# Reordering of the fill schedule (second hidden layer, q projection) and a new source for the high half of the mid-block transposed activations

A Trainium2 kernel in raw Bass, reviewed for correctness before it was run.

## The reference

~~~python
import numpy as np
import jax
import jax.numpy as jnp
def _softmax(x, axis=-1):
    return jax.nn.softmax(x, axis=axis)
def _gelu(x):
    return jax.nn.gelu(x, approximate=True)
def _silu(x):
    return jax.nn.silu(x)
def _sigmoid(x):
    return jax.nn.sigmoid(x)
def _layernorm(x, axis=-1, eps=1e-05):
    m = jnp.mean(x, axis=axis, keepdims=True)
    v = jnp.var(x, axis=axis, keepdims=True)
    return (x - m) / jnp.sqrt(v + eps)
def _scatter_add(tgt, idx, src, axis=0):
    return tgt.at[idx].add(src)
def _segment_sum(src, seg, n):
    return jax.ops.segment_sum(src, seg, n)
kernel_name = 'mk_sandwich_d1_jaxref_r8_aa481d'
def setup_inputs(seed: int=0):
    np.random.seed(seed)
    _w = jnp.asarray
    def _L0_attn_setup():
        import jax, jax.numpy as jnp
        import numpy as np
        B, N, C = (2, 256, 128)
        H = 16
        D = C // H
        key = jax.random.key(seed)
        ks = jax.random.split(key, 5)
        s = 0.02
        return {'x': jax.random.normal(ks[0], (B, N, C), dtype=jnp.float32), 'qkv_w': jax.random.normal(ks[1], (C, 3 * C), dtype=jnp.float32) * s, 'qkv_b': jax.random.normal(ks[2], (3 * C,), dtype=jnp.float32) * s, 'proj_w': jax.random.normal(ks[3], (C, C), dtype=jnp.float32) * s, 'proj_b': jax.random.normal(ks[4], (C,), dtype=jnp.float32) * s}
    _L0_attn_in = _L0_attn_setup()
    def _L0_ffn_setup():
        import jax, jax.numpy as jnp
        import numpy as np
        D_IN, D_HID = (128, 512)
        def _ternary(key, shape):
            return jax.random.randint(key, shape, -1, 2).astype(jnp.float32)
        def _tlin(x, w, s):
            return jnp.einsum('bsi,oi->bso', x, w) * s
        key = jax.random.key(seed)
        ks = jax.random.split(key, 12)
        inv = lambda fan: 1.0 / np.sqrt(fan).astype(np.float32)
        return {'x': jax.random.normal(ks[0], (4, 256, D_IN), dtype=jnp.float32), 'w1_w': _ternary(ks[1], (D_HID, D_IN)), 'w1_s': jax.random.uniform(ks[2], (D_HID,), dtype=jnp.float32) * inv(D_IN), 'w2_w': _ternary(ks[3], (D_HID, D_IN)), 'w2_s': jax.random.uniform(ks[4], (D_HID,), dtype=jnp.float32) * inv(D_IN), 'h1_w': _ternary(ks[5], (D_HID, D_HID)), 'h1_s': jax.random.uniform(ks[6], (D_HID,), dtype=jnp.float32) * inv(D_HID), 'h2_w': _ternary(ks[7], (D_HID, D_HID)), 'h2_s': jax.random.uniform(ks[8], (D_HID,), dtype=jnp.float32) * inv(D_HID), 'w3_w': _ternary(ks[9], (D_IN, D_HID)), 'w3_s': jax.random.uniform(ks[10], (D_IN,), dtype=jnp.float32) * inv(D_HID)}
    _L0_ffn_in = _L0_ffn_setup()
    _d = {'L0_attn_x': _L0_attn_in['x'], 'L0_attn_qkv_w': _L0_attn_in['qkv_w'], 'L0_attn_qkv_b': _L0_attn_in['qkv_b'], 'L0_attn_proj_w': _L0_attn_in['proj_w'], 'L0_attn_proj_b': _L0_attn_in['proj_b'], 'L0_ffn_w1_w': _L0_ffn_in['w1_w'], 'L0_ffn_w1_s': _L0_ffn_in['w1_s'], 'L0_ffn_w2_w': _L0_ffn_in['w2_w'], 'L0_ffn_w2_s': _L0_ffn_in['w2_s'], 'L0_ffn_h1_w': _L0_ffn_in['h1_w'], 'L0_ffn_h1_s': _L0_ffn_in['h1_s'], 'L0_ffn_h2_w': _L0_ffn_in['h2_w'], 'L0_ffn_h2_s': _L0_ffn_in['h2_s'], 'L0_ffn_w3_w': _L0_ffn_in['w3_w'], 'L0_ffn_w3_s': _L0_ffn_in['w3_s']}
    _x0 = _d['L0_attn_x']
    _d['L0_attn_x'] = jax.random.normal(jax.random.fold_in(jax.random.key(seed), 1), (16, 512, 128), dtype=_x0.dtype)
    del _x0
    return _d
def reference(L0_attn_x, L0_attn_qkv_w, L0_attn_qkv_b, L0_attn_proj_w, L0_attn_proj_b, L0_ffn_w1_w, L0_ffn_w1_s, L0_ffn_w2_w, L0_ffn_w2_s, L0_ffn_h1_w, L0_ffn_h1_s, L0_ffn_h2_w, L0_ffn_h2_s, L0_ffn_w3_w, L0_ffn_w3_s):
    def _L0_attn_ref(x, qkv_w, qkv_b, proj_w, proj_b):
        import jax, jax.numpy as jnp
        import numpy as np
        B, N, C = (2, 256, 128)
        H = 16
        D = C // H
        b, n, c = x.shape
        scale = (c // H) ** (-0.5)
        qkv = x @ qkv_w + qkv_b
        qkv = qkv.reshape(b, n, 3, H, D)
        q, k, v = jnp.moveaxis(qkv, 2, 0)
        attn = jnp.einsum('bnhd,bmhd->bhnm', q, k) * scale
        attn = jax.nn.softmax(attn, axis=-1)
        out = jnp.einsum('bhnm,bmhd->bnhd', attn, v).reshape(b, n, c)
        out = out @ proj_w + proj_b
        return out
    def _L0_ffn_ref(x, w1_w, w1_s, w2_w, w2_s, h1_w, h1_s, h2_w, h2_s, w3_w, w3_s):
        import jax, jax.numpy as jnp
        import numpy as np
        D_IN, D_HID = (128, 512)
        def _ternary(key, shape):
            return jax.random.randint(key, shape, -1, 2).astype(jnp.float32)
        def _tlin(x, w, s):
            return jnp.einsum('bsi,oi->bso', x, w) * s
        h = jax.nn.silu(_tlin(x, w1_w, w1_s)) * _tlin(x, w2_w, w2_s)
        h = jax.nn.gelu(_tlin(h, h1_w, h1_s), approximate=False)
        h = jax.nn.gelu(_tlin(h, h2_w, h2_s), approximate=False)
        return _tlin(h, w3_w, w3_s)
    x = L0_attn_x
    x = x + _layernorm(_L0_attn_ref(_layernorm(x, axis=-1), L0_attn_qkv_w, L0_attn_qkv_b, L0_attn_proj_w, L0_attn_proj_b), axis=-1)
    x = x + _layernorm(_L0_ffn_ref(_layernorm(x, axis=-1), L0_ffn_w1_w, L0_ffn_w1_s, L0_ffn_w2_w, L0_ffn_w2_s, L0_ffn_h1_w, L0_ffn_h1_s, L0_ffn_h2_w, L0_ffn_h2_s, L0_ffn_w3_w, L0_ffn_w3_s), axis=-1)
    return x
_drawn_inputs = setup_inputs
def setup_inputs(seed=0):
    import zlib
    import numpy as np
    out = dict(_drawn_inputs(seed))
    spreads = {}
    factors = {}
    for name, (base, spread) in spreads.items():
        noise = np.random.default_rng([zlib.crc32(name.encode()), seed]).standard_normal(out[name].shape)
        drawn = base * np.exp(spread * noise) if base else spread * noise
        out[name] = jnp.asarray(drawn.astype(out[name].dtype))
    for name, factor in factors.items():
        out[name] = (out[name] * factor).astype(out[name].dtype)
    return out
~~~

## The kernel before

This version passed the check below.

Parts that the change does not touch are left out, as marked.

~~~python
import concourse.bass as bass
from concourse import mybir
from contextlib import ExitStack
F32 = mybir.dt.float32
F32R = mybir.dt.float32r
ALU = mybir.AluOpType
ACT = mybir.ActivationFunctionType
AX = mybir.AxisListType
B, N, C, H = 16, 512, 128, 16
D = C // H
P = 128
NT = N // P
G = H // 4
HID = 512
HC = HID // P
QROWS = 3 * 4 * D
MROWS = 8
QUARTERS = 4 * G
LEAD = 6
SCALE = float(D) ** -0.5
EPS = 1e-5
LN_IN, LN_POST, LN_MID, LN_OUT = range(4)
FILLS = (
    [("w3", -3, "act", 1), ("w3T", -3, "dve", 1), ("h2_0", -2, "act", 0), ("xT", 1, "act", 1), ("q", 1, "act", 1),
     ("max1", 0, "act", 1), ("h2_1", -2, "act", 0), ("proj", -1, "act", 1), ("projT", -1, "dve", 1), ("h2_2", -2, "act", 0),
     ("h2_3", -2, "act", 0), ("k", 1, "act", 0), ("v", 1, "dve", 1), ("max2", 0, "act", 1), ("x2T", -1, "act", 0)]
    + [(f"{n}{o}", -1, e, bank) for o in range(HC) for n, e, bank in (("gate", "act", 1), ("up", "dve", 0))]
    + [("max3", 0, "act", 1), ("h1_0", -1, "act", 0), ("h1_1", -1, "act", 0), ("max0", 1, "act", 1),
       ("h1_2", -1, "act", 0), ("h1_3", -1, "act", 0)]
)
H2_STEPS = [(0, 4, 4), (1, 8, 4), (2, 12, 8), (3, 20, 4)]
H1_STEPS = [(0, 44, 4), (1, 48, 4), (2, 52, 8), (3, 60, 4)]
MAX_TURNED = {11: 1, 29: 2, 43: 3, 59: 4}
ORDER = [f[0] for f in FILLS]
STEADY = 4
def sT_bank(u):
    return u % 3 if u < 53 else 0 if u == 53 else (u - 1) % 3
def valid(j):
    return not isinstance(j, int) or 0 <= j < B
def fills_before(b, engine=None):
    if isinstance(b, int):
        return sum(valid(c + off) for c in range(-1, b) for _, off, e, _ in FILLS if engine in (None, e))
    each = sum(engine in (None, e) for _, _, e, _ in FILLS)
    return b * each + (fills_before(STEADY, engine) - STEADY * each)
def fill_count(b, name, engine=None):
    upto = FILLS[:ORDER.index(name) + 1]
    return fills_before(b, engine) + sum(valid(b + off) for _, off, e, _ in upto if engine in (None, e))
def bank_of(name):
    return FILLS[ORDER.index(name)][3]
def fill_engine(name):
    return FILLS[ORDER.index(name)][2]
def bank_user_before(b, name):
    at = ORDER.index(name)
    for n, off, _, _ in reversed(FILLS[:at]):
        if bank_of(n) == bank_of(name) and valid(b + off):
            return b, n
    if isinstance(b, int) and b <= -1:
        return None
    for n, off, _, _ in reversed(FILLS):
        if bank_of(n) == bank_of(name) and valid(b - 1 + off):
            return b - 1, n
    return None
# ... lines 63 to 65 left out
def build(nc, x, qkv_w, qkv_b, proj_w, proj_b, w1_w, w1_s, w2_w, w2_s, h1_w, h1_s, h2_w, h2_s, w3_w, w3_s, out):
    ctx = ExitStack()
    with ctx:
        def sb(name, shape, dt=F32):
            return ctx.enter_context(nc.sbuf_tensor(name, shape, dt))
        def sem(name):
            return ctx.enter_context(nc.semaphore(name))
# ... lines 73 to 86 left out
        h2T = sb("h2T", [P, 2, HC, HID], F32R)
        w3T = sb("w3T", [P, 2, 1, HID], F32R)
        qkvp = sb("qkvp", [P, 2, 4 * C], F32R)
        qk_bias = sb("qk_bias", [P, 2])
# ... lines 91 to 102 left out
        y_out = sb("y_out", [P, NT, C])
        turned = sb("turned", [P, N])
        xT = sb("xT", [P, 2, N], F32R)
        x2T = xT
        q_split = sb("q_split", [P, 3, N], F32R)
        k_split = sb("k_split", [P, 3, N], F32R)
# ... lines 109 to 116 left out
        proj_out = o_chan[:, 1, :]
        ffn_out = turned
        stats = [sb(f"stats{n}", [P, NT, 6]) for n in range(4)]
        mean_var = [sb(f"mean_var{n}", [P, NT, 2]) for n in range(4)]
        rstd = [sb(f"rstd{n}", [P, NT]) for n in range(4)]
        minus_half = sb("minus_half", [P, NT])
        sT_ps = ctx.enter_context(nc.psum_tensor("sT_ps", [P, 3, N], F32))
        s_ps = ctx.enter_context(nc.psum_tensor("s_ps", [P, 2, N], F32))
        o_ps = ctx.enter_context(nc.psum_tensor("o_ps", [P, N], F32))
        fill_ps = ctx.enter_context(nc.psum_tensor("fill_ps", [P, 2, N], F32))
# ... lines 127 to 143 left out
        pv_done = sem("pv_done")
        fill_done = sem("fill_done")
        exp_done = sem("exp_done")
        emptied = {"act": sem("emptied_act"), "dve": sem("emptied_dve")}
        tanh_done = sem("tanh_done")
        gelu_done = sem("gelu_done")
# ... lines 150 to 163 left out
        xT_split = sem("xT_split")
        x2_hi_done = sem("x2_hi_done")
        x2T_split = sem("x2T_split")
        q_hi_done = sem("q_hi_done")
# ... lines 168 to 182 left out
        def turned_weights():
            yield [pre[:, 0, P * o:P * o + P] for o in range(HC)], w1T, 0
            yield [pre[:, 1, P * o:P * o + P] for o in range(HC)], w2T, 0
            yield [pre[:, 2, P * k:P * k + P] for k in range(HC)], w3T, 0
            for src, dst in ((gated, h1T), (acts, h2T)):
                for k in range(HC):
                    yield [src[:, o, P * k:P * k + P] for o in range(HC)], dst, k
        TURNED = 3 + 2 * HC
        WEIGHT_STEP = 46
        block = ctx.enter_context(nc.Block())
        counted = {eng.engine: [eng.alloc_register(f"counted{n}") for n in range(1 + G)]
                   for eng in (nc.sync, nc.vector, nc.gpsimd)}
        def wait_apart(eng, *counts):
            ready = []
# ... lines 197 to 216 left out
        def _(sp):
# ... lines 218 to 244 left out
            def move_o(j, g):
                if not valid(j):
                    return
                wait_apart(sp, (o_emptied, 4 * j + g + 1), (o_scaled, j),
                           *([(emptied["act"], fill_count(j, "x2T", "act"))] if valid(j - 1) else []))
                for i in range(4):
                    h = 4 * g + i
                    sp.dma_start(o_chan[D * h:D * h + D], o_group[32 * i:32 * i + 2 * D, :]).then_inc(o_moved, 16)
            def body(b):
                move_kq(b, 3)
                move_o(b - 1, 3)
                if valid(b + 2) and (not isinstance(b, int) or b + 2 >= 1):
                    wait_apart(sp, (emptied["act"], fill_count(b, "xT", "act")))
                    sp.dma_start(x_in[:], xr[b + 2]).then_inc(x_in_loaded, 16)
                if valid(b):
# ... lines 260 to 272 left out
        def _(pe):
# ... lines 274 to 277 left out
            def turn_weights(n, blocks):
                if n == 0:
                    pe.wait_ge(rows_loaded, 16 * 5)
                    for task in ("max3", "k"):
                        wait(pe, emptied["act"], fill_count(0, task, "act"))
                if n >= 2:
                    pe.wait_ge(w_lo, n)
                for c, src in enumerate(blocks):
                    last = nc.tensor.transpose(fill_ps[:, n % 2, P * c:P * c + P], src, ident[:])
                last.then_inc(wT_turned, 1)
            def begin(b, name):
                before = bank_user_before(b, name)
                if before:
                    e = fill_engine(before[1])
                    wait(pe, emptied[e], fill_count(*before, e))
                return fill_ps[:, bank_of(name), :]
            def split_product(bank, pairs, part=(0, 1)):
                terms = [(w, xs, u, v) for w, xs in pairs for u, v in ((0, 0), (1, 0), (0, 1))]
                n = len(terms)
                for a in range(part[0] * n // part[1], (part[0] + 1) * n // part[1]):
                    w, xs, u, v = terms[a]
                    last = nc.tensor.matmul(bank, w(u), xs(v), start=(a == 0), stop=(a == n - 1))
                return last
            def hidden(b, layer, w, src, plan, u):
                o, start, steps = next(c for c in plan if c[1] <= u < c[1] + c[2])
                name = f"{layer}_{o}"
                bank = begin(b, name) if u == start else fill_ps[:, bank_of(name), :]
                last = split_product(bank, [(lambda u, k=k: w[:, u, k, P * o:P * o + P], lambda v, k=k: src[:, v, k, :])
                                            for k in range(HC)], (u - start, steps))
                if u == start + steps - 1:
                    last.then_inc(fill_done, 1)
            def turn(b, name, src):
                bank = begin(b, name)
                for k in range(NT):
                    last = nc.tensor.transpose(bank[:, P * k:P * k + P], src(k), ident[:])
                last.then_inc(fill_done, 1)
            def fill(b, u):
                if isinstance(b, int) and b == 0 and WEIGHT_STEP <= u < WEIGHT_STEP + TURNED:
                    turn_weights(u - WEIGHT_STEP, list(turned_weights())[u - WEIGHT_STEP][0])
                if isinstance(b, int) and b == 0 and u == 59:
                    pe.wait_ge(w_lo, TURNED + 1)
                if u == 6 and valid(b - 3):
                    wait(pe, emptied["act"], fill_count(b, "w3", "act"))
                    turn(b, "w3T", lambda k: ffn_out[:, P * k:P * k + P])
                if u == 8 and valid(b + 1):
                    wait(pe, normed[LN_IN], 4 * (b + 2))
                    turn(b, "xT", lambda k: x_in[:, k, :])
                if u in (10, 24) and valid(b + 1):
                    wait(pe, xT_split, b + 2)
                    a = u // 24
                    split_product(begin(b, "qk"[a]), [(lambda u: qkvp[:, u, C * a:C * a + C], lambda v: xT[:, v, :])]).then_inc(fill_done, 1)
                if u in MAX_TURNED:
                    g = MAX_TURNED[u]
                    if valid(b + g // 4):
                        wait(pe, max_split_done, 4 * b + g + 1)
                        bank = begin(b, f"max{g % 4}")
                        for k in range(NT):
                            last = nc.tensor.transpose(bank[0:MROWS, P * k:P * k + P], max_split[:, g % 2, k, :], ident[:])
                        last.then_inc(fill_done, 1)
                if u == 16 and valid(b - 1):
                    wait(pe, oT_split, b)
                    split_product(begin(b, "proj"), [(lambda u: qkvp[:, u, 3 * C:4 * C], lambda v: oT[:, v, :])]).then_inc(fill_done, 1)
                if u == 18 and valid(b - 1):
                    wait(pe, emptied["act"], fill_count(b, "proj", "act"))
                    turn(b, "projT", lambda k: proj_out[:, P * k:P * k + P])
                if 4 <= u < 24 and valid(b - 2):
                    if u < 8:
                        wait(pe, *((hid_lo_dve, 3 * (b - 2) + u - 2) if u < 6 else (hid_lo_pool, 5 * (b - 2) + u - 2)))
                    hidden(b, "h2", h2T, hid_a, H2_STEPS, u)
                if 24 <= u < 28 and valid(b + 1):
                    k = u - 24
                    bank = begin(b, "v") if k == 0 else fill_ps[:, bank_of("v"), :]
                    last = split_product(bank[:, P * k:P * k + P],
                                         [(lambda u: xT[:, u, P * k:P * k + P], lambda v: qkvp[:, v, 2 * C:3 * C])])
                    if k == NT - 1:
                        last.then_inc(fill_done, 1)
                if u == 32 and valid(b - 1):
                    wait(pe, normed[LN_MID], 4 * b)
                    turn(b, "x2T", lambda k: mid_norm[:, k, :])
                if 35 <= u < 43 and valid(b - 1):
                    o = (u - 35) // 2
                    wait(pe, x2T_split, b)
                    name, w = (("up", w2T), ("gate", w1T))[u % 2]
                    split_product(begin(b, f"{name}{o}"), [(lambda u: w[:, u, 0, P * o:P * o + P], lambda v: x2T[:, v, :])]).then_inc(fill_done, 1)
                if u >= 44 and valid(b - 1):
                    if u < 47:
# ... lines 364 to 367 left out
                if u < 4 and valid(b - 3):
                    if u == 0:
                        wait(pe, last_lo_done, 2 * (b - 2))
                        begin(b, "w3")
                    last = split_product(fill_ps[:, bank_of("w3"), :], [(lambda u, k=k: w3T[:, u, 0, P * k:P * k + P],
                                                                         lambda v, k=k: hid_b[:, v, k, :]) for k in range(HC)],
                                         (u, 4))
                    if u == 3:
                        last.then_inc(fill_done, 1)
            def transposed_scores(b, t, i):
                g, kt, h, n = t // 4, t % 4, t // 4 * 4 + i, 64 * b + 4 * t + i
                if kt == 0 and i == 0:
                    at = (b - 1, "max0") if g == 0 else (b, f"max{g}")
                    wait(pe, emptied["act"], fill_count(*at, "act"))
                u = 4 * t + i
                wait(pe, exp_done, n + 1 - {53: 2, 54: 4, 55: 2, 56: 4}.get(u, 3))
# ... lines 384 to 412 left out
                        fill(b, 4 * t + i)
                    outputs(b - 1 if t == 0 else b, (t - 1) % QUARTERS)
            iterations(pe, body)
        @block.scalar
        def _(act):
            act.wait_ge(small_loaded, 16 * 8)
            def empty(b, name, dst, src=None, rows=P, **kw):
                act.wait_ge(fill_done, fill_count(b, name))
                src = fill_ps[0:rows, bank_of(name), :]
                nc.scalar.activation(dst, src, ACT.Identity, **kw).then_inc(emptied["act"], 1)
            def gelu(last):
                act.wait_ge(emptied["act"], last)
                for half in (slice(0, 2), slice(2, 4)):
                    nc.scalar.activation(acts[:, half, :], pre[:, half, :], ACT.Gelu).then_inc(gelu_done, 1)
            def empty_h2(b, o):
                empty(b, f"h2_{o}", pre[:, o, :], scale=sh2[:, o:o + 1])
            def empty_maxima(b, g):
                empty(b, f"max{g}", q_rows[QROWS:QROWS + MROWS, g, :], rows=MROWS)
            def other(b, u):
                if u == 0 and valid(b - 2):
                    if valid(b - 3):
                        wait(act, last_lo_done, 2 * (b - 2))
                    gelu(fill_count(b - 1, "h1_3", "act"))
                if u == 3 and valid(b - 3):
                    wait(act, x2T_split, min(b - 1, B) if isinstance(b, int) else b - 1)
                    empty(b, "w3", ffn_out[:], scale=s3[:, 0:1])
                if u == 7 and valid(b - 2):
                    empty_h2(b, 0)
                if u == 8 and valid(b + 1):
                    wait(act, x2T_split, b - 1)
                    empty(b, "xT", turned[:])
                if u == 10 and valid(b + 1):
                    wait(act, xT_split, b + 2)
                    empty(b, "q", turned[:], bias=qk_bias[:, 0:1])
                if u in MAX_TURNED:
                    g = MAX_TURNED[u]
                    if valid(b + g // 4):
                        empty_maxima(b, g % 4)
                if u == 16 and valid(b - 1):
                    empty(b, "proj", proj_out[:], bias=proj_bias[:, 0:1])
                if u in (11, 19, 23) and valid(b - 2):
                    empty_h2(b, {11: 1, 19: 2, 23: 3}[u])
                if u == 20 and valid(b - 2):
                    wait(act, x_mid_done, b - 1)
                    wait(act, out_added, b - 2)
                    nc.scalar.activation(x_kept[:], x_mid[:], ACT.Identity).then_inc(x_mid_kept, 1)
                if u == 24 and valid(b - 2):
                    gelu(fill_count(b, "h2_3", "act"))
                if u == 25 and valid(b + 1):
                    wait(act, q_split_done, b + 2)
                    empty(b, "k", turned[:], bias=qk_bias[:, 1:2])
                if u == 32 and valid(b - 1):
                    wait(act, k_split_done, min(b + 2, B) if isinstance(b, int) else b + 2)
                    empty(b, "x2T", turned[:])
                if u in (35, 37, 39, 41) and valid(b - 1):
                    o = (u - 35) // 2
                    empty(b, f"gate{o}", pre[:, o, :], scale=s1[:, o:o + 1])
                if u in (37, 39, 41, 43) and valid(b - 1):
                    o = (u - 37) // 2
                    act.wait_ge(emptied["act"], fill_count(b, f"gate{o}", "act"))
                    act.wait_ge(emptied["dve"], fill_count(b, f"up{o}", "dve"))
                    nc.scalar.activation(pre[:, o, :], pre[:, o, :], ACT.Tanh, scale=0.5).then_inc(tanh_done, 1)
                if u in (44, 45, 46, 48) and valid(b - 2):
                    k = min(u - 44, 3)
                    if k % 2 == 0:
                        wait(act, gelu_done, 4 * (b - 2) + 3 + k // 2)
                    nc.scalar.activation(hid_b[:, 0, k, :], acts[:, k, :], ACT.Identity).then_inc(last_hi_done, 1)
                if u in (47, 51, 59, 63) and valid(b - 1):
                    o = (47, 51, 59, 63).index(u)
                    empty(b, f"h1_{o}", pre[:, o, :], scale=sh1[:, o:o + 1])
            def body(b):
                for t in range(QUARTERS):
                    for i in range(4):
# ... lines 486 to 493 left out
            iterations(act, body)
        @block.vector
        def _(dve):
            nc.vector.memset(k_rows[:, 0:H // 2, :].bitcast(F32), 0.0).then_inc(zeros_dve, 1)
            nc.vector.memset(o_ps[:], 0.0).then_inc(zeros_dve, 1)
            dve.wait_ge(qkvp_loaded, 16 * 2)
            nc.vector.tensor_copy(qkvp[:, 0, :], pre[:, 3, :]).then_inc(w_hi, 1)
            dve.wait_ge(w_hi, 1)
            nc.vector.tensor_tensor(qkvp[:, 1, :], pre[:, 3, :], qkvp[:, 0, :].bitcast(F32), ALU.subtract).then_inc(w_lo, 1)
            def split_weights(n, dst, k):
                dve.wait_ge(wT_turned, n + 1)
                nc.vector.tensor_copy(dst[:, 0, k, :], fill_ps[:, n % 2, :]).then_inc(w_hi, 1)
                dve.wait_ge(w_hi, n + 2)
                nc.vector.tensor_tensor(dst[:, 1, k, :], fill_ps[:, n % 2, :], dst[:, 0, k, :].bitcast(F32), ALU.subtract).then_inc(w_lo, 1)
            def take_stats(ln, src, tiles=range(NT)):
                for k in tiles:
                    nc.vector.bn_stats(stats[ln][:, k, :], src[:, k, :]).then_inc(stats_done[ln], 1)
            def aggregate(ln, j):
                wait_apart(dve, (stats_done[ln], 4 * (j + 1)))
                for k in range(NT):
                    nc.vector.bn_aggr(mean_var[ln][:, k, :], stats[ln][:, k, :]).then_inc(mean_done[ln], 1)
            def normalise(ln, j, dst, src, tiles=range(NT)):
                dve.wait_ge(rstd_done[ln], j + 1)
                for k in tiles:
                    nc.vector.tensor_scalar(dst[:, k, :], src[:, k, :], mean_var[ln][:, k, 0:1], rstd[ln][:, k:k + 1],
                                            ALU.subtract, ALU.mult).then_inc(normed[ln], 1)
            def tokens(a):
# ... lines 521 to 523 left out
            def empty_o(j, g):
# ... lines 525 to 527 left out
                wait(dve, o_moved, 64 * (4 * j + g))
                nc.vector.tensor_copy(o_group[:], o_ps[:]).then_inc(o_emptied, 1)
            def split_hi(dst, src, part):
                nc.vector.tensor_copy(dst[:, 0, part, :], src[:, part, :]).then_inc(hid_hi_done, 1)
            def split_lo(dst, src, part):
                nc.vector.tensor_tensor(dst[:, 1, part, :], src[:, part, :], dst[:, 0, part, :].bitcast(F32), ALU.subtract).then_inc(hid_lo_dve, 1)
            def other(b, u):
                if isinstance(b, int) and b == 0 and WEIGHT_STEP <= u < WEIGHT_STEP + TURNED:
# ... lines 536 to 540 left out
                if u == 3 and valid(b - 2):
                    dve.wait_ge(hid_hi_done, 6 * (b - 2) + 5)
                    split_lo(hid_a, acts, slice(0, 1))
                    wait_apart(dve, (gelu_done, 4 * (b - 2) + 2))
                    split_hi(hid_a, acts, slice(2, 4))
                    split_lo(hid_a, acts, slice(1, 2))
                if u == 7 and valid(b - 3):
                    dve.wait_ge(fill_done, fill_count(b, "w3T"))
                    wait(dve, out_stored, 16 * (b - 3))
                    nc.vector.tensor_copy(y_out[:], tokens_of_bank("w3T")).then_inc(emptied["dve"], 1)
                if u == 4:
                    empty_o(b - 1, 3)
                if u in (20, 37, 52):
                    empty_o(b, (u - 20) // 16)
                if u in (12, 13) and valid(b - 3):
                    dve.wait_ge(emptied["dve"], fill_count(b, "w3T", "dve"))
                    take_stats(LN_OUT, y_out, range(2 * u - 24, 2 * u - 22))
                if u == 9 and valid(b + 1):
                    wait_apart(dve, (emptied["act"], fill_count(b, "xT", "act")))
                    nc.vector.tensor_copy(xT[:, 0, :], turned[:]).then_inc(x_hi_done, 1)
                if u == 13 and valid(b - 3):
                    aggregate(LN_OUT, b - 3)
                if 8 <= u < 12 and valid(b - 1):
                    dve.wait_ge(o_moved, 256 * b)
                    part = slice(P * (u - 8), P * (u - 7))
                    nc.vector.reciprocal(o_chan[:, 1, part], o_chan[:, 1, part]).then_inc(sums_inverted, 1)
                if u == 12 and valid(b - 1):
                    dve.wait_ge(sums_inverted, 4 * b)
                    nc.vector.tensor_tensor(o_chan[:, 0, :], o_chan[:, 0, :], o_chan[:, 1, :], ALU.mult).then_inc(o_scaled, 1)
                    wait_apart(dve, (o_scaled, b), (oT_split, b - 1))
                    nc.vector.tensor_copy(oT[:, 0, :], o_chan[:, 0, :]).then_inc(o_hi_done, 1)
                if u == 14 and valid(b + 1):
                    wait_apart(dve, (emptied["act"], fill_count(b, "q", "act")),
                               *((kq_moved[g], 80 * (b + 1)) for g in range(G)))
                    nc.vector.tensor_copy(q_split[:, 0:2, :], twice(turned)).then_inc(q_hi_done, 1)
                if u in (16, 17) and valid(b - 3):
                    normalise(LN_OUT, b - 3, y_out, y_out, range(2 * u - 32, 2 * u - 30))
                if u == 19 and valid(b - 1):
                    dve.wait_ge(fill_done, fill_count(b, "projT"))
                    nc.vector.tensor_copy(y_post[:], tokens_of_bank("projT")).then_inc(emptied["dve"], 1)
                    dve.wait_ge(emptied["dve"], fill_count(b, "projT", "dve"))
                    take_stats(LN_POST, y_post)
                if u == 20 and valid(b - 1):
                    aggregate(LN_POST, b - 1)
                if u in (22, 23) and valid(b - 1):
                    normalise(LN_POST, b - 1, y_post, y_post, range(2 * u - 44, 2 * u - 42))
                if u in (26, 27) and valid(b - 1):
                    dve.wait_ge(x_mid_done, b)
                    take_stats(LN_MID, x_mid, range(2 * u - 52, 2 * u - 50))
                if u == 28:
                    if valid(b - 1):
                        aggregate(LN_MID, b - 1)
                    if valid(b + 1):
                        dve.wait_ge(fill_done, fill_count(b, "v"))
                        wait(dve, v_placed, 4 * (b + 1))
                        nc.vector.tensor_copy(v_tok[:], tokens_of_bank("v")).then_inc(emptied["dve"], 1)
                if u == 29 and valid(b + 1):
                    wait_apart(dve, (emptied["act"], fill_count(b, "k", "act")))
                    nc.vector.tensor_copy(k_split[:, 0:3:2, :], twice(turned)).then_inc(k_hi_done, 1)
                if u in (30, 31) and valid(b - 1):
                    normalise(LN_MID, b - 1, mid_norm, x_mid, range(2 * u - 60, 2 * u - 58))
                if u == 33 and valid(b - 1):
                    wait_apart(dve, (emptied["act"], fill_count(b, "x2T", "act")))
                    nc.vector.tensor_copy(x2T[:, 0, :], turned[:]).then_inc(x2_hi_done, 1)
                if valid(b - 1) and 36 <= u <= 42 and u % 2 == 0:
                    o = (u - 36) // 2
                    dve.wait_ge(fill_done, fill_count(b, f"up{o}"))
                    dve.wait_ge(emptied["act"], fill_count(b, f"gate{o}", "act"))
                    nc.vector.scalar_tensor_tensor(out=gated[:, o, :], in0=fill_ps[:, bank_of(f"up{o}"), :], scalar=s2_half[:, o:o + 1],
                                                   in1=pre[:, o, :], op0=ALU.mult, op1=ALU.mult).then_inc(emptied["dve"], 1)
                if valid(b - 1) and 38 <= u <= 44 and u % 2 == 0:
                    o = (u - 38) // 2
                    wait(dve, tanh_done, 4 * (b - 1) + o + 1)
                    wait(dve, emptied["dve"], fill_count(b, f"up{o}", "dve"))
                    nc.vector.scalar_tensor_tensor(out=gated[:, o, :], in0=pre[:, o, :], scalar=1.0, in1=gated[:, o, :], op0=ALU.add,
                                                   op1=ALU.mult).then_inc(silu_done, 1)
                if valid(b - 1) and 39 <= u <= 45 and u % 2:
                    o = (u - 39) // 2
                    wait_apart(dve, (silu_done, 4 * (b - 1) + o + 1))
                    split_hi(hid_a, gated, slice(o, o + 1))
                    if o == HC - 1:
                        dve.wait_ge(hid_hi_done, 6 * (b - 1) + 4)
                        split_lo(hid_a, gated, slice(o, o + 1))
                if u in (48, 49) and valid(b + 2):
                    dve.wait_ge(x_in_loaded, 16 * (b + 3))
                    take_stats(LN_IN, x_in, range(2 * u - 96, 2 * u - 94))
                if u == 50 and valid(b + 2):
                    aggregate(LN_IN, b + 2)
                if u in (54, 56) and valid(b + 2):
                    normalise(LN_IN, b + 2, x_in, x_in, range(u - 54, u - 52))
            def tokens_of_bank(name):
                return fill_ps[:, bank_of(name), :].rearrange("p (k c) -> p k c", c=C)
            def maximum(b, t, i):
                j, g, qt = score_tile(b, t)
                if not valid(j):
                    return
                n = 64 * j + 16 * g + 4 * qt + i
                dve.wait_ge(s_done, n + 1)
                nc.vector.reduce_max(maxes[:, g % 2, qt, i:i + 1], s_ps[:, i % 2, :], AX.X).then_inc(max_done, 1)
                if (qt, i) == (3, 3):
                    hi = max_split[:, g % 2, :, 0:4].bitcast(F32R)
                    dve.wait_ge(max_done, n + 1)
                    nc.vector.tensor_scalar(hi, maxes[:, g % 2, :, :], -1.0, None, ALU.mult).then_inc(max_hi_done, 1)
                    dve.wait_ge(max_hi_done, 4 * j + g + 1)
                    nc.vector.scalar_tensor_tensor(out=max_split[:, g % 2, :, 4:8].bitcast(F32R), in0=maxes[:, g % 2, :, :], scalar=-1.0,
                                                   in1=max_split[:, g % 2, :, 0:4], op0=ALU.mult, op1=ALU.subtract).then_inc(max_split_done, 1)
            def body(b):
# ... lines 648 to 651 left out
            dve.wait_ge(small_loaded, 16 * 8)
            nc.vector.tensor_scalar(s2_half[:], s2[:], 0.5, None, ALU.mult).then_inc(halved, 1)
            dve.wait_ge(halved, 1)
            dve.wait_ge(x_in_loaded, 16)
# ... lines 656 to 660 left out
        def _(pool):
# ... lines 662 to 665 left out
            pool_ops.memset(v_cols[:, :, :, 1:2 * D:2], 1.0).then_inc(consts_pool, 1)
            pool.wait_ge(consts_pool, 1)
            pool_ops.affine_select(out=ident[:], in_=ident[:], compare_op=ALU.not_equal, fill=1.0, base=0,
                                   pattern=[[-1, P]], channel_multiplier=1).then_inc(consts_pool, 1)
            pool_ops.memset(k_rows[:, H // 2:H, :].bitcast(F32), 0.0).then_inc(consts_pool, 1)
            pool.wait_ge(small_loaded, 16 * 8)
            def inverse_deviation(ln, j):
                wait_apart(pool, (mean_done[ln], 4 * (j + 1)))
                pool_ops.tensor_scalar(rstd[ln][:], mean_var[ln][:, :, 1], EPS, None, ALU.add).then_inc(eps_added[ln], 1)
                pool.wait_ge(eps_added[ln], j + 1)
                pool_ops.tensor_tensor(rstd[ln][:], rstd[ln][:], minus_half[:], ALU.pow).then_inc(rstd_done[ln], 1)
            def split(j, dst, src, hi_done, split_done):
                pool.wait_ge(hi_done, j + 1)
                pool_ops.tensor_tensor(dst[:, 1, :], src, dst[:, 0, :].bitcast(F32), ALU.subtract).then_inc(split_done, 1)
            def split_hidden(dst, src, part):
                return pool_ops.tensor_tensor(dst[:, 1, part, :], src[:, part, :], dst[:, 0, part, :].bitcast(F32), ALU.subtract)
            def place_v(j, g):
                if not valid(j):
                    return
                pool.wait_ge(emptied["dve"], fill_count(j - 1, "v", "dve"))
                wait(pool, pv_done, 16 * (j - 1) + 4 * g + 4)
                for kt in range(NT):
                    src = v_tok[:, kt, 32 * g:32 * g + 32].rearrange("p (h d) -> p h d", d=D)
                    bias = v_bias[:, 32 * g:32 * g + 32].rearrange("p (h d) -> p h d", d=D)
                    last = pool_ops.tensor_tensor(v_cols[:, kt, 4 * g:4 * g + 4, 0:2 * D:2], src, bias, ALU.add)
                last.then_inc(v_placed, 1)
            def body(b):
                if valid(b - 2):
                    pool.wait_ge(hid_hi_done, 6 * (b - 2) + 6)
                    for k in (2, 3):
                        split_hidden(hid_a, acts, slice(k, k + 1)).then_inc(hid_lo_pool, 1)
                place_v(b, 3)
                if valid(b + 1):
                    split(b + 1, xT, turned[:], x_hi_done, xT_split)
                if valid(b - 1):
                    split(b - 1, oT, o_chan[:, 0, :], o_hi_done, oT_split)
                if valid(b - 3):
                    inverse_deviation(LN_OUT, b - 3)
                if valid(b + 1):
                    pool.wait_ge(q_hi_done, b + 2)
                    pool_ops.tensor_tensor(q_split[:, 2, :], turned[:], q_split[:, 0, :].bitcast(F32), ALU.subtract).then_inc(q_split_done, 1)
                if valid(b - 3):
                    pool.wait_ge(normed[LN_OUT], 4 * (b - 2))
                    pool_ops.tensor_tensor(y_out[:], y_out[:], x_kept[:], ALU.add).then_inc(out_added, 1)
                if valid(b - 1):
                    inverse_deviation(LN_POST, b - 1)
                    pool.wait_ge(normed[LN_POST], 4 * b)
                    pool.wait_ge(x_res_loaded, 16 * b)
                    wait(pool, x_mid_kept, b - 1)
                    pool_ops.tensor_tensor(x_mid[:], y_post[:], x_res[:], ALU.add).then_inc(x_mid_done, 1)
                    inverse_deviation(LN_MID, b - 1)
                if valid(b + 1):
                    pool.wait_ge(k_hi_done, b + 2)
                    pool_ops.tensor_tensor(k_split[:, 1, :], turned[:], k_split[:, 0, :].bitcast(F32), ALU.subtract).then_inc(k_split_done, 1)
                if valid(b - 1):
                    split(b - 1, x2T, turned[:], x2_hi_done, x2T_split)
                place_v(b + 1, 0)
                if valid(b - 1):
                    for o in range(HC - 1):
                        pool.wait_ge(hid_hi_done, 6 * (b - 1) + o + 1)
                        split_hidden(hid_a, gated, slice(o, o + 1)).then_inc(hid_lo_pool, 1)
                place_v(b + 1, 1)
                if valid(b - 2):
                    for half in (0, 1):
                        pool.wait_ge(last_hi_done, 4 * (b - 2) + 2 * half + 2)
                        split_hidden(hid_b, acts, slice(2 * half, 2 * half + 2)).then_inc(last_lo_done, 1)
                if valid(b + 2):
                    inverse_deviation(LN_IN, b + 2)
                place_v(b + 1, 2)
            inverse_deviation(LN_IN, 0)
            iterations(pool, body)
INPUTS = ["L0_attn_x", "L0_attn_qkv_w", "L0_attn_qkv_b", "L0_attn_proj_w", "L0_attn_proj_b", "L0_ffn_w1_w", "L0_ffn_w1_s",
          "L0_ffn_w2_w", "L0_ffn_w2_s", "L0_ffn_h1_w", "L0_ffn_h1_s", "L0_ffn_h2_w", "L0_ffn_h2_s", "L0_ffn_w3_w", "L0_ffn_w3_s"]
def kernel(**inputs):
    import numpy as np
    import concourse.bacc as bacc
    from concourse.bass_utils import run_bass_kernel_spmd
    nc = bacc.Bacc("TRN2", target_bir_lowering=False, num_devices=1)
    arrays, args = {}, []
    for name in INPUTS:
        a = np.ascontiguousarray(inputs[name])
        arrays[f"in_{name}"] = a
        args.append(nc.dram_tensor(f"in_{name}", a.shape, mybir.dt.from_np(a.dtype), kind="ExternalInput").ap())
    args.append(nc.dram_tensor("out_x", (B, N, C), F32, kind="ExternalOutput").ap())
    build(nc, *args)
    r = run_bass_kernel_spmd(nc, [arrays], core_ids=[0])
    return r.results[0]["out_x"]
~~~

## The change

The change shortens two dependency chains in the software-pipelined block. The q projection moves from step 10 to step 12, and the longer eight-step slot moves from `h2_2` to `h2_3`. `FILLS`, the ScalarE emptying steps and the VectorE q split follow the new order. The high half of `x2T` is now taken by VectorE straight from the PSUM fill bank while ScalarE copies the same bank to `turned`, so the GpSimd low-half subtraction and the gate/up products can start sooner.

~~~diff
--- before.py
+++ after.py
@@ -20,16 +20,16 @@
 SCALE = float(D) ** -0.5
 EPS = 1e-5
 LN_IN, LN_POST, LN_MID, LN_OUT = range(4)
 FILLS = (
-    [("w3", -3, "act", 1), ("w3T", -3, "dve", 1), ("h2_0", -2, "act", 0), ("xT", 1, "act", 1), ("q", 1, "act", 1),
-     ("max1", 0, "act", 1), ("h2_1", -2, "act", 0), ("proj", -1, "act", 1), ("projT", -1, "dve", 1), ("h2_2", -2, "act", 0),
+    [("w3", -3, "act", 1), ("w3T", -3, "dve", 1), ("h2_0", -2, "act", 0), ("xT", 1, "act", 1), ("max1", 0, "act", 1),
+     ("h2_1", -2, "act", 0), ("q", 1, "act", 1), ("h2_2", -2, "act", 0), ("proj", -1, "act", 1), ("projT", -1, "dve", 1),
      ("h2_3", -2, "act", 0), ("k", 1, "act", 0), ("v", 1, "dve", 1), ("max2", 0, "act", 1), ("x2T", -1, "act", 0)]
     + [(f"{n}{o}", -1, e, bank) for o in range(HC) for n, e, bank in (("gate", "act", 1), ("up", "dve", 0))]
     + [("max3", 0, "act", 1), ("h1_0", -1, "act", 0), ("h1_1", -1, "act", 0), ("max0", 1, "act", 1),
        ("h1_2", -1, "act", 0), ("h1_3", -1, "act", 0)]
 )
-H2_STEPS = [(0, 4, 4), (1, 8, 4), (2, 12, 8), (3, 20, 4)]
+H2_STEPS = [(0, 4, 4), (1, 8, 4), (2, 12, 4), (3, 16, 8)]
 H1_STEPS = [(0, 44, 4), (1, 48, 4), (2, 52, 8), (3, 60, 4)]
 MAX_TURNED = {11: 1, 29: 2, 43: 3, 59: 4}
 ORDER = [f[0] for f in FILLS]
 STEADY = 4
@@ -321,9 +321,9 @@
                     turn(b, "w3T", lambda k: ffn_out[:, P * k:P * k + P])
                 if u == 8 and valid(b + 1):
                     wait(pe, normed[LN_IN], 4 * (b + 2))
                     turn(b, "xT", lambda k: x_in[:, k, :])
-                if u in (10, 24) and valid(b + 1):
+                if u in (12, 24) and valid(b + 1):
                     wait(pe, xT_split, b + 2)
                     a = u // 24
                     split_product(begin(b, "qk"[a]), [(lambda u: qkvp[:, u, C * a:C * a + C], lambda v: xT[:, v, :])]).then_inc(fill_done, 1)
                 if u in MAX_TURNED:
@@ -440,19 +440,19 @@
                     empty_h2(b, 0)
                 if u == 8 and valid(b + 1):
                     wait(act, x2T_split, b - 1)
                     empty(b, "xT", turned[:])
-                if u == 10 and valid(b + 1):
+                if u == 12 and valid(b + 1):
                     wait(act, xT_split, b + 2)
                     empty(b, "q", turned[:], bias=qk_bias[:, 0:1])
                 if u in MAX_TURNED:
                     g = MAX_TURNED[u]
                     if valid(b + g // 4):
                         empty_maxima(b, g % 4)
                 if u == 16 and valid(b - 1):
                     empty(b, "proj", proj_out[:], bias=proj_bias[:, 0:1])
-                if u in (11, 19, 23) and valid(b - 2):
-                    empty_h2(b, {11: 1, 19: 2, 23: 3}[u])
+                if u in (11, 15, 23) and valid(b - 2):
+                    empty_h2(b, {11: 1, 15: 2, 23: 3}[u])
                 if u == 20 and valid(b - 2):
                     wait(act, x_mid_done, b - 1)
                     wait(act, out_added, b - 2)
                     nc.scalar.activation(x_kept[:], x_mid[:], ACT.Identity).then_inc(x_mid_kept, 1)
@@ -568,9 +568,9 @@
                     dve.wait_ge(sums_inverted, 4 * b)
                     nc.vector.tensor_tensor(o_chan[:, 0, :], o_chan[:, 0, :], o_chan[:, 1, :], ALU.mult).then_inc(o_scaled, 1)
                     wait_apart(dve, (o_scaled, b), (oT_split, b - 1))
                     nc.vector.tensor_copy(oT[:, 0, :], o_chan[:, 0, :]).then_inc(o_hi_done, 1)
-                if u == 14 and valid(b + 1):
+                if u == 15 and valid(b + 1):
                     wait_apart(dve, (emptied["act"], fill_count(b, "q", "act")),
                                *((kq_moved[g], 80 * (b + 1)) for g in range(G)))
                     nc.vector.tensor_copy(q_split[:, 0:2, :], twice(turned)).then_inc(q_hi_done, 1)
                 if u in (16, 17) and valid(b - 3):
@@ -598,11 +598,11 @@
                     wait_apart(dve, (emptied["act"], fill_count(b, "k", "act")))
                     nc.vector.tensor_copy(k_split[:, 0:3:2, :], twice(turned)).then_inc(k_hi_done, 1)
                 if u in (30, 31) and valid(b - 1):
                     normalise(LN_MID, b - 1, mid_norm, x_mid, range(2 * u - 60, 2 * u - 58))
-                if u == 33 and valid(b - 1):
-                    wait_apart(dve, (emptied["act"], fill_count(b, "x2T", "act")))
-                    nc.vector.tensor_copy(x2T[:, 0, :], turned[:]).then_inc(x2_hi_done, 1)
+                if u == 32 and valid(b - 1):
+                    wait_apart(dve, (fill_done, fill_count(b, "x2T")))
+                    nc.vector.tensor_copy(x2T[:, 0, :], fill_ps[:, bank_of("x2T"), :]).then_inc(x2_hi_done, 1)
                 if valid(b - 1) and 36 <= u <= 42 and u % 2 == 0:
                     o = (u - 36) // 2
                     dve.wait_ge(fill_done, fill_count(b, f"up{o}"))
                     dve.wait_ge(emptied["act"], fill_count(b, f"gate{o}", "act"))
@@ -717,8 +717,9 @@
                 if valid(b + 1):
                     pool.wait_ge(k_hi_done, b + 2)
                     pool_ops.tensor_tensor(k_split[:, 1, :], turned[:], k_split[:, 0, :].bitcast(F32), ALU.subtract).then_inc(k_split_done, 1)
                 if valid(b - 1):
+                    pool.wait_ge(emptied["act"], fill_count(b, "x2T", "act"))
                     split(b - 1, x2T, turned[:], x2_hi_done, x2T_split)
                 place_v(b + 1, 0)
                 if valid(b - 1):
                     for o in range(HC - 1):
~~~

## The check

The check is the build for the chip, then a run in the instruction-level simulator with its race detector on. The run must end, and the outputs must be finite and agree with the reference within bounds. The ways it can end:

A. it passes
B. a data race: two accesses to the same memory (SBUF, PSUM or DRAM) that nothing orders, a PSUM bank conflict among them
C. a semaphore race: a wait that different increments can meet, or an increment or clear that is not ordered with a wait and can change what the wait sees
D. deadlock or hang: instructions wait on each other for ever, whether the build finds the cycle, the simulator stops, or the run times out
E. NaN or inf turns up in an output or on the way
F. wrong values: finite, but they differ from the reference by more than the check allows
G. a read of memory that was never written or still holds another tile's data, or an access out of bounds
H. the build refuses the kernel: no space, an operand or instruction that the hardware rules do not allow, or a check of the builder such as low-precision accumulation
I. the chip stops the program with an error

## The review, before the run

**Fill order on PE.** With the new steps, `fill_done` rises in this order: w3 (3), w3T (6), h2_0 (7), xT (8), max1 (11), h2_1 (11), q (12), h2_2 (15), proj (16), projT (18), h2_3 (23), k (24), v (27), max2 (29), x2T (32). At u=11 the `MAX_TURNED` branch precedes `hidden`, so max1 comes before h2_1. This is exactly the new `FILLS`.

**Emptying order.** ScalarE runs w3, h2_0, xT, max1, h2_1, q (12), h2_2 (15), proj (16), h2_3 (23), k, max2, x2T, which matches the "act" entries. The "dve" entries keep their order. Each iteration still has 22 act fills, so the symbolic counts hold.

**Bank reuse.** In bank 1, max1 waits for xT, q for max1, and proj for q. In bank 0, h2_2 begins at 12 after the h2_1 emptying at 11, and h2_3 begins at 16 after the h2_2 emptying at 15. At b=-1 max1 is invalid, so q falls back to xT. At b=15 xT is invalid, so max1 falls back to w3T on "dve". All of these are correct.

**Accumulation.** `h2_2` in four steps issues three of its twelve terms per step. `h2_3` in eight steps uses cuts 0,1,3,4,6,7,9,10,12, as `h2_2` did before. Nothing else writes bank 0 between steps 16 and 23.

**Deadlock.** PE at 12 needs `xT_split` (VectorE 9, then GpSimd) and ScalarE 11, both earlier. VectorE at 15 needs ScalarE 12. VectorE at 32 waits for PE's fill at 32, which needs `normed[LN_MID]` from VectorE 30 and 31 and the k emptying at ScalarE 25. A same-slot wait already exists for up0 at 36. No cycle appears.

**`turned`.** ScalarE writes x2T after `k_split_done`. VectorE no longer reads `turned` there. GpSimd does, and the new `pool.wait_ge(emptied["act"], fill_count(b, "x2T", "act"))` replaces the ordering that `x2_hi_done` used to carry. The next writers wait on `x2T_split`.

**`xT`/`x2T`.** The new `fill_done` wait places the VectorE write after the k and v products that read `xT`.

**Bank 0 after x2T.** `up0` needs the VectorE read finished. The path `x2_hi_done` → GpSimd → `x2T_split` → PE `wait(pe, x2T_split, b)` provides that, and `begin` waits for ScalarE's emptying.

**Numerics and dtype.** An fp32 PSUM to F32R `tensor_copy` is already used in `split_weights`. `turned` is an unscaled Identity copy of the same bank, so the low half is unchanged.

**Least trusted place: two readers of one PSUM bank.** `bank_of("x2T")` is 0. At step 32 ScalarE executes `empty(b, "x2T", turned[:])`, reading all 128 partitions by 512 columns of bank 0. At the same step VectorE executes `nc.vector.tensor_copy(x2T[:, 0, :], fill_ps[:, bank_of("x2T"), :])` over the same range.

Both are released by the same `fill_done` value. ScalarE's only other wait is `k_split_done`, which concerns `turned`. VectorE no longer waits on `emptied["act"]`, and ScalarE never waits on `x2_hi_done` before its read. The first point where the two paths meet is on GpSimd, after both reads.

The Trainium skill's PSUM page says different engines must not touch one bank and quadrant at the same time. It counts a ScalarE read against a VectorE read as a collision. By the cycle formulas on the skill's "VectorE: DVE Perf Modes" page, the reads last roughly (120+512)/0.96 ≈ 660 ns and (172+512)/1.2 ≈ 570 ns, so starting on one event they overlap.

In the code shown, the old version gave each fill bank one draining engine, and VectorE read `turned` from SBUF. The first occurrence is b=1, when `valid(b - 1)` first holds. Data flow is otherwise correct, so a checker that ignores read/read pairs would pass this.

Chances: A 0.36, B 0.55, C 0.01, D 0.03, E 0.005, F 0.015, G 0.01, H 0.01, I 0.01.

Forecast: B

## The result

The version failed with a data race.

~~~text
PsumBankConflict: PSUM bank conflict (core 0): Activation READ(fill_ps) and the earlier DVE READ(fill_ps) both use PSUM bank 6, partitions 0-31, and nothing orders them: the earlier instruction is DVE instruction #247 and engine Activation is only synchronized with DVE instructions through #245. Two engines may not access one 2048-byte PSUM bank within the same 32-partition quadrant at the same time, reads included and whether or not their bytes overlap (here partitions 0-127 on DVE and 0-127 on Activation): the bank is one single-ported RAM per partition and the hardware does not arbitrate. On trn2 the NEFF runs to completion and NRT reports TRAINIUM_NC_ERROR_TYPE_PSUM_COLLISION (NRT_EXEC_COMPLETED_WITH_ERR, code 1004), a colliding read can return corrupted data and a colliding Activation or DVE write is mostly dropped; measured for every pairing of a PE write, an Activation read or write and a DVE read or write in one block, clean across quadrants and across banks. Order the two with a semaphore wait, or put them on different banks. (neuron-cc's scheduler fences such pairs, in a pass concourse does not run; Tile serializes the accesses to each PSUM bank.)
Prior Instruction I-7454 : DVE TensorCopy wait:S[fill_done]>=22 out=[dt.float32r@xT_set:[[1024, 128], [1, 512]]] in=[dt.float32@fill_ps_set:[[1024, 128], [1, 512]]]  update:S[x2_hi_done]++1
Current Instruction I-5436 : ACT Activation wait:S[fill_done]>=22 out=[dt.float32@turned_set:[[512, 128], [1, 512]]] in=[dt.float32@fill_ps_set:[[1024, 128], [1, 512]], 0, 1, 0] func=ActivationFunctionType.Identity  update:S[emptied_act]++1
~~~

## The repair

A later version passed the same check. Against the failing version:

~~~diff
--- before.py
+++ after.py
@@ -593,21 +593,21 @@
                     if valid(b + 1):
                         dve.wait_ge(fill_done, fill_count(b, "v"))
                         wait(dve, v_placed, 4 * (b + 1))
                         nc.vector.tensor_copy(v_tok[:], tokens_of_bank("v")).then_inc(emptied["dve"], 1)
                 if u == 29 and valid(b + 1):
                     wait_apart(dve, (emptied["act"], fill_count(b, "k", "act")))
                     nc.vector.tensor_copy(k_split[:, 0:3:2, :], twice(turned)).then_inc(k_hi_done, 1)
                 if u in (30, 31) and valid(b - 1):
                     normalise(LN_MID, b - 1, mid_norm, x_mid, range(2 * u - 60, 2 * u - 58))
-                if u == 32 and valid(b - 1):
-                    wait_apart(dve, (fill_done, fill_count(b, "x2T")))
-                    nc.vector.tensor_copy(x2T[:, 0, :], fill_ps[:, bank_of("x2T"), :]).then_inc(x2_hi_done, 1)
+                if u == 33 and valid(b - 1):
+                    wait_apart(dve, (emptied["act"], fill_count(b, "x2T", "act")))
+                    nc.vector.tensor_copy(x2T[:, 0, :], turned[:]).then_inc(x2_hi_done, 1)
                 if valid(b - 1) and 36 <= u <= 42 and u % 2 == 0:
                     o = (u - 36) // 2
                     dve.wait_ge(fill_done, fill_count(b, f"up{o}"))
                     dve.wait_ge(emptied["act"], fill_count(b, f"gate{o}", "act"))
                     nc.vector.scalar_tensor_tensor(out=gated[:, o, :], in0=fill_ps[:, bank_of(f"up{o}"), :], scalar=s2_half[:, o:o + 1],
                                                    in1=pre[:, o, :], op0=ALU.mult, op1=ALU.mult).then_inc(emptied["dve"], 1)
                 if valid(b - 1) and 38 <= u <= 44 and u % 2 == 0:
                     o = (u - 38) // 2
                     wait(dve, tanh_done, 4 * (b - 1) + o + 1)
@@ -712,19 +712,18 @@
                     pool.wait_ge(normed[LN_POST], 4 * b)
                     pool.wait_ge(x_res_loaded, 16 * b)
                     wait(pool, x_mid_kept, b - 1)
                     pool_ops.tensor_tensor(x_mid[:], y_post[:], x_res[:], ALU.add).then_inc(x_mid_done, 1)
                     inverse_deviation(LN_MID, b - 1)
                 if valid(b + 1):
                     pool.wait_ge(k_hi_done, b + 2)
                     pool_ops.tensor_tensor(k_split[:, 1, :], turned[:], k_split[:, 0, :].bitcast(F32), ALU.subtract).then_inc(k_split_done, 1)
                 if valid(b - 1):
-                    pool.wait_ge(emptied["act"], fill_count(b, "x2T", "act"))
                     split(b - 1, x2T, turned[:], x2_hi_done, x2T_split)
                 place_v(b + 1, 0)
                 if valid(b - 1):
                     for o in range(HC - 1):
                         pool.wait_ge(hid_hi_done, 6 * (b - 1) + o + 1)
                         split_hidden(hid_a, gated, slice(o, o + 1)).then_inc(hid_lo_pool, 1)
                 place_v(b + 1, 1)
                 if valid(b - 2):
                     for half in (0, 1):
~~~

## Which parts matter

Each of these was run through the same check:

- only the part of the repair at lines 602 to 604 (from `if u == 32 and valid(b - 1):`) of the failing version: passed the check
- only the part of the repair at lines 721 to 721 (from `pool.wait_ge(emptied["act"], fill_count(b, "x2T", "act"))`) of the failing version: failed with a data race, as before

## Why

**The fault.** The change gave the `x2T` fill a second reader of its PSUM bank. At step 32 ScalarE runs `empty(b, "x2T", turned[:])`, which reads `fill_ps[0:rows, bank_of(name), :]`. At the same step VectorE now runs `nc.vector.tensor_copy(x2T[:, 0, :], fill_ps[:, bank_of("x2T"), :])`. `FILLS` puts `x2T` in fill bank 0. The PSUM tensors in the printed code take 3, 2, 1 and 2 banks in that order, which fits the tool's "PSUM bank 6".

**What each reader waits for.** VectorE waits for `(fill_done, fill_count(b, "x2T"))`. ScalarE waits for the same count inside `empty`, and before it for `k_split_done`, which protects `turned`. Neither waits for the other. Both instructions in the message carry `S[fill_done]>=22`, so one PE increment releases both.

**The trip.** The number 22 identifies it.
- Iteration -1 makes 5 fills: xT, q, k, v and max0.
- Iteration 0 makes 8: the same five plus max1, max2 and max3.
- Iteration 1, up to and including x2T, makes 9: xT, max1, q, proj, projT, k, v, max2 and x2T.

The sum is 5 + 8 + 9 = 22, so this is b=1, the first iteration with `valid(b - 1)`.

**Why nothing orders them.** The message says Activation is synchronized with DVE only through #245, while the copy is #247. The latest VectorE work that ScalarE learns of in the visible code comes through PE, which waits for `normed[LN_MID]` before turning `x2T`. That work precedes the copy. Which printed line #245 is cannot be settled from the message.

The two paths do meet on GpSimd, which waits for `emptied["act"]` and, inside `split`, for `x2_hi_done`. That point lies after both reads.

**What removes it.** The part at lines 602 to 604, run alone, passed. It waits for `(emptied["act"], fill_count(b, "x2T", "act"))` and copies from `turned` at step 33. VectorE no longer touches the bank for this fill, and its read of `turned` comes after ScalarE's write. This cures the fault: ScalarE is again the only drain of the fill, and PE's `begin` for up0 already waits for that drain. The cost is that the high half waits for the copy again.

**What has nothing to do with it.** Removing `pool.wait_ge(emptied["act"], fill_count(b, "x2T", "act"))` alone failed with a data race, as before. In the failing version that wait was useful: it orders GpSimd's read of `turned` after ScalarE's write. Once VectorE waits for `emptied["act"]` before raising `x2_hi_done`, the wait is redundant, and the run that kept it passed.

The reordered `FILLS`, `H2_STEPS` and the q steps remain in the repaired version, which passes, so they are not at fault.

**Not settled.** The three lines of the passing part were not separated. Keeping VectorE's PSUM read but waiting first for ScalarE's emptying would also order the pair (not run). Nor is it shown whether the move to step 33 is needed for correctness (not run).

## On a chip

It would do harm whenever the two reads overlap in time. The Trainium skill's PSUM page reports that a ScalarE read and a VectorE read overlapping on one bank and quadrant raised `PSUM_COLLISION` (status 1004) on every measured execute and mostly returned wrong data. Here one `fill_done` value releases both full-bank reads, so they can overlap, but this kernel was not run on a chip.

## The review in hindsight

The forecast was right, and so was the place. The deciding step was to ask what orders the two readers, not only reader against writer: "ScalarE never waits on `x2_hi_done` before its read", and the paths first meet on GpSimd "after both reads". It also gave the right trip, b=1, which the count of 22 in the message confirms, and it cleared the reordered schedule, which the repaired version keeps.

One statement is wrong as worded: "the old version gave each fill bank one draining engine". Bank 0 was already drained by ScalarE for `k` and by VectorE for `up0`. What was single was the drain of each fill, with PE's `begin` separating one fill's drain from the next. The conclusion does not depend on the slip.

The 0.36 left on passing rested on a checker that might ignore pairs of reads. The hardware rule the review cited already counts such a pair as a collision.

## What to carry to other kernels

When a second engine is made to read a PSUM bank directly so as not to wait for another engine's copy, look for a wait between the two readers. Two reads of one bank and quadrant by different engines at the same time conflict on this chip, even though they would be harmless as data flow. A shared release by the producer's semaphore is not an order, and a join on a third engine after both reads comes too late.
